# A change to a kernel

A Trainium2 kernel in raw Bass. Each change is traced through the code before it is run; then its result is given, and at the end why.

## The inputs

The reference program's inputs, by name, type and shape:

~~~text
x: float32 [4096, 256]
adj: float32 [4096, 4096]
L0_gnn_W: float32 [256, 256]
L0_gnn_b: float32 [256]
L1_gnn_W: float32 [256, 256]
~~~

## The kernel

This version passes the check below.

~~~python
from contextlib import ExitStack
import concourse.bass as bass
from concourse import mybir
P = 128
N = 4096
F = 256
T = N // P
PAIRS = T // 2
GT = 8
GROUPS = T // GT
WT = 16
SLOTS = GT // 2
KS = 8
CS = 4
KT = F // P
HALF = N // 2
BITS = 32
G = F + 2
F32 = mybir.dt.float32
F32R = mybir.dt.float32r
BF16 = mybir.dt.bfloat16
I32 = mybir.dt.int32
U8 = mybir.dt.uint8
U16 = mybir.dt.uint16
U32 = mybir.dt.uint32
ALU = mybir.AluOpType
ACT = mybir.ActivationFunctionType
LN_EPS = 1e-5
EPS = 1e-10
ATANH_MAX = 0.99999988079071044921875
SERIES_BELOW = 0.25
SERIES = [1.0 / (2 * n + 1) for n in range(9)]
def adj_resnorm(nc, x, adj, w0, bias, w1, out):
    x_rows = x.rearrange("(k w c) f -> w k (c f)", k=KS, c=CS)
    out_rows = out.rearrange("(k w c) f -> k w (c f)", k=KS, c=CS)
    adj_rows = adj.rearrange("(k w c) j -> k c w j", k=KS, c=CS)
    with ExitStack() as ctx:
        def sb(name, shape, dt):
            return ctx.enter_context(nc.sbuf_tensor(name, shape, dt))
        def psum(name, shape, dt):
            return ctx.enter_context(nc.psum_tensor(name, shape, dt))
        def sem(name):
            return ctx.enter_context(nc.semaphore(name))
        feats = sb("feats", [P, T, 2, G], F32R)
        bits = sb("bits", [P, 2, N], U16)
        nodes = sb("nodes", [P, T, F], F32)
        wide = sb("wide", [P, T * G], F32)
        planes = sb("planes", [P, BITS, 2 * P], U16)
        pass0 = sb("pass0", [P, BITS * 2 * P], U16)
        ones_zeros = sb("ones_zeros", [P, 2, BITS, P], F32R)
        w0_sb = sb("w0_sb", [P, KT, F], F32)
        w1_sb = sb("w1_sb", [P, KT, F], F32)
        bias_sb = sb("bias_sb", [P, F], F32)
        ident = sb("ident", [P, P], F32)
        ones_bf = sb("ones_bf", [P, 1], BF16)
        junk = sb("junk", [P, F], F32)
        junk2 = sb("junk2", [P, F], F32)
        stats = sb("stats", [P, GT, 6], F32)
        moments = sb("moments", [P, GT, 2], F32)
        rows_of = {n: sb(n, [P, T], F32) for n in (
            "inv_deg", "mean", "ratio", "mx_ss", "nom_ss", "u_ss")}
        small = {n: sb(n, [P, T], F32) for n in (
            "half", "neg_half", "rstd", "x_norm", "v0", "v1", "v2", "v3", "arg", "fun", "atanh", "gamma1", "scale",
            "ss", "den", "alpha", "mx_norm", "inv_den", "coef", "length", "warm")}
        spread = sb("spread", [P, GROUPS, 2, GT], F32)
        roots = sb("roots", [P, GROUPS, 2, GT], F32)
        exponents = sb("exponents", [P, 2, GT], F32)
        below = sb("below", [P, T], U32)
        mask = pass0[:, 0:N].bitcast(U8).rearrange("p (b j) -> p b j", b=2)
        mask_words = pass0[:, 0:N].bitcast(I32).rearrange("p (b j) -> p b j", b=2)
        colsum = pass0[:, N:N + N // 2].bitcast(I32)
        colsum_bytes = pass0[:, N:N + N // 2].bitcast(U8)
        fold4 = pass0[:, 6144:7168].bitcast(I32)
        fold2 = pass0[:, 7168:7680].bitcast(I32)
        packed = pass0[:, 7680:8192].bitcast(I32).rearrange("p (b j) -> p b j", b=2)
        packed_f32 = pass0[:, 7680:8192].bitcast(F32).rearrange("p (b j) -> p b j", b=2)
        planes_of = [planes[:, :, :], pass0[:, :].rearrange("p (s i) -> p s i", s=BITS)]
        scratch = planes[:, :, :].rearrange("p b i -> p (b i)")
        xT = scratch[:, 0:2 * 2 * F].bitcast(F32).rearrange("p (b f) -> p b f", b=2)
        hid = scratch[:, 4 * F:8 * F].bitcast(F32).rearrange("p (b f) -> p b f", b=2)
        x_ring = nodes[:, 0:2 * CS, :]
        counts = pass0[:, 0:N].bitcast(BF16)
        x1_ring = pass0[:, 0:N].bitcast(F32).rearrange("p (b f) -> p b f", b=GT)
        x1T = pass0[:, 6144:7168].bitcast(F32).rearrange("p (b f) -> p b f", b=2)
        chunks = wide[:, 0:4 * HALF].rearrange("p (q j) -> p q j", q=4)
        x_again = wide[:, 0:T * F].rearrange("p (t f) -> p t f", t=T)
        mx = x_again
        sums = wide[:, :].rearrange("p (t g) -> p t g", t=T)
        p_rows = psum("p_rows", [P, 2, 512], F32)
        p_dense = psum("p_dense", [P, 2, 512], F32)
        p_bits = psum("p_bits", [P, 512], F32)
        p_sums = psum("p_sums", [P, 2, 512], F32)
        p_deg = psum("p_deg", [P, 512], F32)
        w_landed = sem("w_landed")
        x_landed = [sem(f"x_landed{i}") for i in range(2)]
        xa_landed = [sem(f"xa_landed{i}") for i in range(GROUPS)]
        adj_landed = [sem(f"adj_landed{i}") for i in range(4)]
        const_ready = sem("const_ready")
        x_transposed = sem("x_transposed")
        xT_stored = sem("xT_stored")
        dense_done = sem("dense_done")
        split_step = sem("split_step")
        chunk_masked = sem("chunk_masked")
        fold_step = sem("fold_step")
        packed_ready = sem("packed_ready")
        bytes_counted = sem("bytes_counted")
        bits_transposed = sem("bits_transposed")
        bits_stored = sem("bits_stored")
        unpacked = sem("unpacked")
        converted = sem("converted")
        product_done = sem("product_done")
        sums_stored = sem("sums_stored")
        counts_ready = sem("counts_ready")
        deg_done = sem("deg_done")
        wait_passed = sem("wait_passed")
        x1_ready = sem("x1_ready")
        mx_stored = sem("mx_stored")
        feats_ready = sem("feats_ready")
        nom_ss_done = sem("nom_ss_done")
        hid_ready = sem("hid_ready")
        hi_done = sem("hi_done")
        step = sem("step")
        square_arg = sem("square_arg")
        pow_arg = sem("pow_arg")
        pow_done = sem("pow_done")
        act_arg = sem("act_arg")
        act_done = sem("act_done")
        warmed = sem("warmed")
        u_ss_done = sem("u_ss_done")
        rows_out = sem("rows_out")
        out_stored = sem("out_stored")
        block = ctx.enter_context(nc.Block())
        @block.sync
        def _(sp):
            sp.dma_start(w0_sb[:, :, :], w0.rearrange("(k p) n -> p k n", p=P)).then_inc(w_landed, 16)
            sp.dma_start(bias_sb[:, :], bias.rearrange("(a n) -> a n", a=1).broadcast_to((P, F))).then_inc(w_landed, 16)
            sp.dma_start(w1_sb[:, :, :], w1.rearrange("(k p) n -> p k n", p=P)).then_inc(w_landed, 16)
            with sp.Fori(0, KS) as k:
                for c in range(CS):
                    for h in range(2):
                        q = 2 * (c % 2) + h
                        sp.wait_ge(chunk_masked, 2 * CS * k + 2 * c + h + 1)
                        sp.dma_start(chunks[:, q, :], adj_rows[bass.ds(k, 1), c, :, h * HALF:(h + 1) * HALF])\
                            .then_inc(adj_landed[q], 16)
            for g in range(GROUPS):
                sp.wait_ge(chunk_masked, 4 + 2 * T - GROUPS + g + 1)
                sp.dma_start(x_again[:, GT * g:GT * (g + 1), :].rearrange("p (k c) f -> p k (c f)", c=CS),
                             x_rows[:, GT // CS * g:GT // CS * (g + 1), :]).then_inc(xa_landed[g], 16)
            with sp.Fori(0, GROUPS) as g:
                for h in range(2):
                    k = 2 * g + h
                    sp.wait_ge(rows_out, k + 1)
                    sp.dma_start(out_rows[bass.ds(k, 1), :, :],
                                 nodes[:, bass.ds(CS * k, CS), :].rearrange("p c f -> p (c f)"))\
                        .then_inc(out_stored, 16)
            sp.wait_ge(out_stored, 16 * KS)
        @block.gpsimd
        def _(pool):
            pool.memset(ident[:, :], 0.0).then_inc(const_ready, 1)
            pool.wait_ge(const_ready, 1)
            pool.affine_select(out=ident[:, :], in_=ident[:, :], compare_op=ALU.not_equal, fill=1.0, base=0,
                               pattern=[[-1, P]], channel_multiplier=1).then_inc(const_ready, 1)
            pool.memset(ones_bf[:, :], 1.0).then_inc(const_ready, 1)
            pool.memset(small["half"][:, :], 0.5)
            pool.memset(small["neg_half"][:, :], -0.5)
            pool.memset(exponents[:, 0, :], -0.5)
            pool.memset(exponents[:, 1, :], 0.5)
            pool.memset(colsum, 0)
            pool.memset(feats[:, :, 0, F + 1:G].bitcast(F32), 1.0)
            pool.memset(feats[:, :, 1, F + 1:G].bitcast(F32), 0.0).then_inc(const_ready, 1)
            pool.wait_ge(const_ready, 4)
            pool.sem_inc(bytes_counted, 2)
            with pool.Fori(0, PAIRS) as v:
                for b in range(2):
                    pool.wait_ge(chunk_masked, 4 + 4 * v + 2 * b + 2)
                    pool.wait_ge(bytes_counted, 2 + 2 * v + b)
                    pool.tensor_tensor(colsum, colsum, mask_words[:, b, :], ALU.add)\
                        .then_inc(bytes_counted, 1)
            def power(n, exponent, width):
                pool.wait_ge(pow_arg, n + 1)
                pool.tensor_tensor(small["v1"][:, 0:width], small["v0"][:, 0:width], exponent[:, 0:width], ALU.pow)\
                    .then_inc(pow_done, 1)
            for q in range(GROUPS):
                pool.wait_ge(pow_arg, q + 1)
                pool.tensor_tensor(roots[:, q, :, :], spread[:, q, :, :], exponents[:, :, :], ALU.pow)\
                    .then_inc(pow_done, 1)
            for q in range(T // WT):
                power(GROUPS + q, small["half"], WT)
            with pool.Fori(0, GROUPS) as g:
                power(GROUPS + T // WT + 3 * g, small["half"], 2 * GT)
                power(GROUPS + T // WT + 3 * g + 1, small["half"], GT)
                power(GROUPS + T // WT + 3 * g + 2, small["neg_half"], GT)
        @block.scalar
        def _(act):
            def load_x(k, par):
                act.dma_start(x_ring[:, par * CS:(par + 1) * CS, :].rearrange("p c f -> p (c f)"),
                              x_rows[:, bass.ds(k, 1), :]).then_inc(x_landed[par], 16)
            act.sem_inc(nom_ss_done, 1)
            act.sem_inc(u_ss_done, 1)
            act.sem_inc(warmed, 1)
            act.sem_inc(mx_stored, 4)
            load_x(0, 0)
            load_x(1, 1)
            def store_xT(n, b, dst=xT):
                act.wait_ge(x_transposed, n + 1)
                act.wait_ge(dense_done, n + 1)
                act.activation(dst[:, b, :], p_rows[:, b, 0:F], ACT.Copy).then_inc(xT_stored, 1)
            def high_part(n, b):
                act.wait_ge(hid_ready, 2 + n + 1)
                act.activation(feats[:, bass.ds(n, 1), 0, 0:F], hid[:, b, :], ACT.Copy).then_inc(hi_done, 1)
            def chunk(kk, last):
                for par in range(2):
                    for c in range(CS):
                        n = 8 * kk + 4 * par + c
                        if not (last and par == 1 and c == CS - 1):
                            store_xT(n + 1, (c + 1) % 2)
                        high_part(n, c % 2)
                        if c == CS - 2 and not last:
                            act.wait_ge(x_landed[par], 16 * (kk + 1))
                            load_x(2 * kk + 2 + par, par)
            def store_bits(v):
                act.wait_ge(bits_transposed, 2 + 2 * v + 2)
                act.activation(bits[:, :, bass.ds(2 * P * v, 2 * P)],
                               p_bits[:, 0:2 * P].bitcast(U16).rearrange("p (i h) -> p h i", h=2),
                               ACT.Copy).then_inc(bits_stored, 1)
            store_xT(0, 0)
            with act.Fori(0, KS // 4) as kk:
                chunk(kk, False)
            store_bits(0)
            for kk in range(KS // 4, KS // 2):
                chunk(kk, kk == KS // 2 - 1)
            def convert(v, b, buf=0):
                act.wait_ge(unpacked, v + 1)
                act.wait_ge(product_done, 2 * v + b + 1)
                act.activation(ones_zeros[:, b, :, :], planes_of[buf][:, :, b * P:(b + 1) * P], ACT.Copy)\
                    .then_inc(converted, 1)
            def store_sums(n, dst, src):
                act.wait_ge(product_done, 2 + n + 1)
                act.activation(dst, src, ACT.Copy).then_inc(sums_stored, 1)
            def store0(s, b):
                store_sums(2 * s + b, nodes[:, bass.ds(2 * s + b, 1), :], p_sums[:, b, 0:F])
            def store1(s, b):
                act.wait_ge(product_done, 2 + T + 2 * s + b + 1)
                act.wait_ge(nom_ss_done, 2 * s + b + 1)
                act.activation(junk[:, :], p_sums[:, b, 0:F], ACT.Square,
                               accum_out=rows_of["nom_ss"][:, bass.ds(2 * s + b, 1)]).then_inc(nom_ss_done, 1)
                act.wait_ge(nom_ss_done, 2 * s + b + 2)
                store_sums(T + 2 * s + b, sums[:, bass.ds(2 * s + b, 1), :], p_sums[:, b, 0:G])
            convert(0, 0)
            with act.Fori(0, PAIRS - 1) as s:
                convert(s, 1)
                store_bits(s + 1)
                convert(s + 1, 0)
                store0(s, 0)
                store0(s, 1)
            convert(PAIRS - 1, 1)
            store0(PAIRS - 1, 0)
            store0(PAIRS - 1, 1)
            def function(n, which, following, width=GT):
                act.wait_ge(act_arg, n + 1)
                act.activation(small["fun"][:, 0:width], small["arg"][:, 0:width], which).then_inc(act_done, 1)
                act.wait_ge(warmed, n + 1)
                act.activation(small["warm"][:, 0:1], small["half"][:, 0:1], following).then_inc(warmed, 1)
            def rows_of_group(q, served, last=False):
                for i in range(GT):
                    t = GT * q + i
                    b = i % 2
                    if not (last and i == GT - 1):
                        store_xT(T + t + 1, (b + 1) % 2, x1T)
                    act.wait_ge(dense_done, 2 + T + t + 1)
                    act.activation(mx[:, bass.ds(t, 1), :], p_dense[:, b, 0:F], ACT.Copy).then_inc(mx_stored, 1)
                    act.wait_ge(mx_stored, 4 + 2 * t)
                    act.activation(junk[:, :], p_dense[:, b, 0:F], ACT.Square,
                                   accum_out=rows_of["mx_ss"][:, bass.ds(t, 1)]).then_inc(mx_stored, 1)
                    if i in served:
                        function(*served[i])
            store_xT(T, 0, x1T)
            rows_of_group(0, {})
            rows_of_group(1, {})
            rows_of_group(2, {1: (0, ACT.Ln, ACT.Tanh, T)})
            rows_of_group(3, {3: (1, ACT.Tanh, ACT.Tanh, WT)}, last=True)
            convert(PAIRS, 0)
            function(T // WT, ACT.Tanh, ACT.Ln, WT)
            convert(PAIRS, 1)
            def functions(g, piece):
                base = 1 + T // WT + 4 * g
                if piece == 0:
                    function(base, ACT.Ln, ACT.Tanh)
                    function(base + 1, ACT.Tanh, ACT.Ln)
                if piece == 1:
                    function(base + 2, ACT.Ln, ACT.Tanh)
                if piece == 2:
                    act.wait_ge(square_arg, g + 1)
                    for i in range(GT):
                        t = GT * g + i
                        act.wait_ge(u_ss_done, t + 1)
                        act.activation(junk2[:, :], sums[:, bass.ds(t, 1), 0:F], ACT.Square,
                                       accum_out=rows_of["u_ss"][:, bass.ds(t, 1)]).then_inc(u_ss_done, 1)
                    function(base + 3, ACT.Tanh, ACT.Ln)
            def products(g, with_functions=True, first=False, last=False):
                for slot in range(SLOTS):
                    s = SLOTS * g + slot
                    if not (first and slot == 0):
                        convert(PAIRS + s, 1, slot % 2)
                    if with_functions and slot > 0:
                        functions(g - 1, slot - 1)
                    if not (last and slot == SLOTS - 1):
                        convert(PAIRS + s + 1, 0, (slot + 1) % 2)
                    store1(s, 0)
                    store1(s, 1)
            products(0, False, first=True)
            with act.Fori(1, GROUPS - 1) as g:
                products(g)
            products(GROUPS - 1, last=True)
            for piece in range(SLOTS - 1):
                functions(GROUPS - 1, piece)
        @block.tensor
        def _(pe):
            pe.sem_inc(dense_done, 2)
            pe.sem_inc(bits_transposed, 2)
            pe.sem_inc(product_done, 2)
            pe.wait_ge(const_ready, 4)
            pe.wait_ge(w_landed, 48)
            def transpose_rows(rows, b):
                for k in range(KT):
                    last = pe.transpose(p_rows[:, b, k * P:(k + 1) * P], rows[:, k * P:(k + 1) * P], ident[:, :])
                last.then_inc(x_transposed, 1)
            def dense(n, b, rows_T, w):
                pe.wait_ge(xT_stored, n + 1)
                for k in range(KT):
                    last = pe.matmul(p_dense[:, b, 0:F], rows_T[:, b, k * P:(k + 1) * P], w[:, k, :],
                                     start=(k == 0), stop=(k == KT - 1))
                last.then_inc(dense_done, 1)
            def features(kk, last=False):
                for c in range(2 * CS):
                    if c % CS == CS - 1 and not (last and c > CS):
                        nxt = (c + 1) // CS % 2
                        pe.wait_ge(x_landed[nxt], 16 * (kk + (2 if nxt == 0 else 1)))
                    if not (last and c == 2 * CS - 1):
                        transpose_rows(x_ring[:, (c + 1) % (2 * CS), :], (c + 1) % 2)
                    pe.wait_ge(hid_ready, 2 * CS * kk + c + 1)
                    dense(2 * CS * kk + c, c % 2, xT, w0_sb)
            def transpose_bits(v):
                pe.wait_ge(packed_ready, 2 * v + 2)
                pe.wait_ge(bits_stored, v + 1)
                for b in range(2):
                    pe.transpose(p_bits[:, b * P:(b + 1) * P], packed_f32[:, b, :], ident[:, :])\
                        .then_inc(bits_transposed, 1)
            pe.wait_ge(x_landed[0], 16)
            transpose_rows(x_ring[:, 0, :], 0)
            with pe.Fori(0, KS // 4) as kk:
                features(kk)
            transpose_bits(0)
            for kk in range(KS // 4, KS // 2):
                features(kk, last=kk == KS // 2 - 1)
            def product_part(b, width, tiles):
                for t in tiles:
                    plane = 8 * (t % CS) + t // CS
                    for part in range(2):
                        last = pe.matmul(p_sums[:, b, 0:width], ones_zeros[:, b, plane, :],
                                         feats[:, t, part, 0:width],
                                         start=(t == 0 and part == 0),
                                         stop=(t == T - 1 and part == 1))
                return last
            def product(n, b, width):
                pe.wait_ge(converted, n + 1)
                pe.wait_ge(sums_stored, n + 1)
                product_part(b, width, range(T)).then_inc(product_done, 1)
            pe.wait_ge(split_step, 2 + T)
            with pe.Fori(0, PAIRS - 2) as s:
                transpose_bits(s + 1)
                for b in range(2):
                    product(2 * s + b, b, F)
            transpose_bits(PAIRS - 1)
            product(T - 4, 0, F)
            pe.wait_ge(counts_ready, 1)
            by_tile = counts.rearrange("p (k w c) -> p k w c", k=KS, c=CS)
            for k in range(KS):
                for c in range(CS):
                    last = pe.matmul(p_deg[:, CS * k + c:CS * k + c + 1], by_tile[:, k, :, c], ones_bf[:, :],
                                     start=True, stop=True)
            last.then_inc(deg_done, 1)
            product(T - 3, 1, F)
            product(T - 2, 0, F)
            product(T - 1, 1, F)
            def x1_dense(q, last=False):
                for i in range(GT):
                    t = GT * q + i
                    if not (last and i == GT - 1):
                        pe.wait_ge(x1_ready, t + 2)
                        transpose_rows(x1_ring[:, (i + 1) % GT, :], (i + 1) % 2)
                    pe.wait_ge(mx_stored, 2 * t + 2)
                    dense(T + t, i % 2, x1T, w1_sb)
            pe.wait_ge(x1_ready, 1)
            transpose_rows(x1_ring[:, 0, :], 0)
            with pe.Fori(0, GROUPS - 1) as q:
                x1_dense(q)
            x1_dense(GROUPS - 1, last=True)
            for first, end in ((0, WT), (WT, T - GT), (T - GT, T)):
                for b in range(2):
                    if first == 0:
                        pe.wait_ge(converted, T + b + 1)
                        pe.wait_ge(sums_stored, T + b + 1)
                    pe.wait_ge(feats_ready, end)
                    last = product_part(b, G, range(first, end))
                    if end == T:
                        last.then_inc(product_done, 1)
            with pe.Fori(1, PAIRS) as s:
                for b in range(2):
                    product(T + 2 * s + b, b, G)
        @block.vector
        def _(dve):
            dve.sem_inc(chunk_masked, 4)
            dve.sem_inc(hid_ready, 2)
            dve.sem_inc(split_step, 2)
            dve.sem_inc(bits_stored, 1)
            dve.sem_inc(sums_stored, 2)
            dve.wait_ge(w_landed, 48)
            def split(n, b):
                lo = feats[:, bass.ds(n, 1), 1, 0:F]
                hi = feats[:, bass.ds(n, 1), 0, 0:F]
                dve.wait_ge(hi_done, n + 1)
                dve.tensor_tensor(lo, hid[:, b, :], hi.bitcast(F32), ALU.subtract).then_inc(split_step, 1)
            def hidden(n, b):
                dve.wait_ge(dense_done, 2 + n + 1)
                dve.wait_ge(split_step, n + 1)
                dve.tensor_tensor(hid[:, b, :], p_dense[:, b, 0:F], bias_sb[:, :], ALU.add).then_inc(hid_ready, 1)
            def mask_half(v, b, h):
                if h == 0:
                    dve.wait_ge(bytes_counted, 2 * v + b + 1)
                dve.wait_ge(adj_landed[2 * b + h], 16 * (v + 1))
                dve.tensor_scalar(mask[:, b, h * HALF:(h + 1) * HALF], chunks[:, 2 * b + h, :], 0.0, None,
                                  ALU.not_equal).then_inc(chunk_masked, 1)
            def fold(v, b):
                n = 2 * v + b
                words = mask_words[:, b, :]
                dve.wait_ge(chunk_masked, 4 + 2 * n + 2)
                dve.scalar_tensor_tensor(out=fold4, in0=words[:, 512:1024], scalar=4, in1=words[:, 0:512],
                                         op0=ALU.logical_shift_left, op1=ALU.bitwise_or).then_inc(fold_step, 1)
                dve.wait_ge(fold_step, 2 * n + 1)
                dve.scalar_tensor_tensor(out=fold2, in0=fold4[:, 256:512], scalar=2, in1=fold4[:, 0:256],
                                         op0=ALU.logical_shift_left, op1=ALU.bitwise_or).then_inc(fold_step, 1)
                dve.wait_ge(fold_step, 2 * n + 2)
                dve.wait_ge(bits_transposed, n + 1)
                dve.scalar_tensor_tensor(out=packed[:, b, :], in0=fold2[:, 128:256], scalar=1, in1=fold2[:, 0:128],
                                         op0=ALU.logical_shift_left, op1=ALU.bitwise_or).then_inc(packed_ready, 1)
            def pack(v, b):
                mask_half(v, b, 0)
                mask_half(v, b, 1)
                fold(v, b)
            def unpack(v, rows):
                dve.wait_ge(bits_stored, 1 + v + 1)
                unpack_rows(v, rows)
            def unpack_rows(v, rows, buf=0, ahead=1):
                if not isinstance(v, int) or v > 0:
                    dve.wait_ge(converted, 2 * (v - ahead + 1))
                for h in range(2):
                    for s in range(16):
                        last = dve.tensor_scalar(planes_of[buf][:, 16 * h + s, :], bits[:, h, rows], s, 1,
                                                 ALU.logical_shift_right, ALU.bitwise_and)
                last.then_inc(unpacked, 1)
            with dve.Fori(0, 2) as v:
                hidden(T // 2 * v, 0)
                for i in range(T // 2):
                    n = T // 2 * v + i
                    if i < T // 2 - 1:
                        hidden(n + 1, (i + 1) % 2)
                    split(n, i % 2)
                    if i % 8 == 1:
                        mask_half(v, i // 8, 0)
                    if i % 8 == 4:
                        mask_half(v, i // 8, 1)
                    if i % 8 == 6:
                        fold(v, i // 8)
            dve.wait_ge(split_step, 2 + T)
            unpack(0, bass.ds(0, 2 * P))
            with dve.Fori(0, PAIRS - 2) as s:
                pack(s + 2, 0)
                unpack(s + 1, bass.ds(2 * P * (s + 1), 2 * P))
                pack(s + 2, 1)
            dve.wait_ge(bytes_counted, 2 + T)
            dve.tensor_copy(counts, colsum_bytes).then_inc(counts_ready, 1)
            unpack(PAIRS - 1, bass.ds(2 * P * (PAIRS - 1), 2 * P))
            class Steps:
                base, made = 0, 0
            def link(ins):
                Steps.made += 1
                ins.then_inc(step, 1)
                dve.wait_ge(step, Steps.base + Steps.made)
            def settle():
                dve.sem_inc(wait_passed, 1)
            class Asked:
                pow, act = 0, 0
            class Rows:
                width = T
            def sm(n):
                return small[n][:, 0:Rows.width]
            def ts(dst, a, s1, s2, op0, op1=None):
                if op1 is None:
                    link(dve.tensor_scalar(sm(dst), sm(a), s1, None, op0))
                else:
                    link(dve.tensor_scalar(sm(dst), sm(a), s1, s2, op0, op1))
            def tt(dst, a, b, op=ALU.mult):
                link(dve.tensor_tensor(sm(dst), sm(a), sm(b), op))
            def recip(dst, a):
                link(dve.reciprocal(sm(dst), sm(a)))
            def power(meanwhile=lambda: None):
                dve.sem_inc(pow_arg, 1)
                Asked.pow += 1
                meanwhile()
                dve.wait_ge(pow_done, Asked.pow)
                settle()
            def ask_function():
                dve.sem_inc(act_arg, 1)
                Asked.act += 1
            def await_function():
                dve.wait_ge(act_done, Asked.act)
                settle()
            def norm_of(dst, sum_of_squares, meanwhile=lambda: None):
                ts("v0", sum_of_squares, EPS * EPS, None, ALU.max)
                power(meanwhile)
                link(dve.tensor_copy(sm(dst), sm("v1")))
            def norm_from(dst, factor, length):
                tt("v2", factor, length)
                link(dve.scalar_tensor_tensor(out=sm("v2"), in0=sm("v2"), scalar=-1.0, in1=sm("v2"), op0=ALU.mult,
                                              op1=ALU.max))
                ts(dst, "v2", EPS, None, ALU.max)
            def atanh_of(a, meanwhile=lambda: None):
                ts("v1", a, ATANH_MAX, None, ALU.min)
                ts("v2", "v1", -1.0, 1.0, ALU.mult, ALU.add)
                ts("v3", "v1", 1.0, None, ALU.add)
                recip("v2", "v2")
                tt("arg", "v3", "v2")
                ask_function()
                tt("v2", "v1", "v1")
                ts("v3", "v2", SERIES[-1], None, ALU.mult)
                for c in SERIES[-2:0:-1]:
                    link(dve.scalar_tensor_tensor(out=sm("v3"), in0=sm("v3"), scalar=c, in1=sm("v2"), op0=ALU.add,
                                                  op1=ALU.mult))
                link(dve.scalar_tensor_tensor(out=sm("v3"), in0=sm("v3"), scalar=SERIES[0], in1=sm("v1"), op0=ALU.add,
                                              op1=ALU.mult))
                link(dve.tensor_scalar(below[:, 0:Rows.width], sm("v1"), SERIES_BELOW, None, ALU.is_lt))
                meanwhile()
                await_function()
                ts("atanh", "fun", 0.5, None, ALU.mult)
                settle()
                link(dve.copy_predicated(sm("atanh"), below[:, 0:Rows.width], sm("v3")))
            def row(t):
                return nodes[:, bass.ds(t, 1), :].rearrange("p a f -> p (a f)")
            def stats_of(q, residual):
                for i in range(GT):
                    last = residual(GT * q + i)
                link(last)
                settle()
                for i in range(GT):
                    last = dve.bn_stats(stats[:, i, :], row(GT * q + i))
                link(last)
                settle()
                for i in range(GT):
                    last = dve.bn_aggr(moments[:, i, :], stats[:, i, :])
                link(last)
            dve.wait_ge(deg_done, 1)
            link(dve.reciprocal(rows_of["inv_deg"][:, :], p_deg[:, 0:T]))
            def residual0(g):
                dve.wait_ge(xa_landed[g], 16)
                dve.wait_ge(sums_stored, 2 + GT * (g + 1))
                stats_of(g, lambda t: dve.scalar_tensor_tensor(
                    out=row(t), in0=row(t), scalar=rows_of["inv_deg"][:, bass.ds(t, 1)],
                    in1=x_again[:, bass.ds(t, 1), :].rearrange("p a f -> p (a f)"), op0=ALU.mult, op1=ALU.add))
                dve.tensor_scalar(spread[:, g, 1, :], moments[:, :, 1], float(F), 1e-38, ALU.mult,
                                  ALU.max)
                link(dve.tensor_scalar(spread[:, g, 0, :], moments[:, :, 1], LN_EPS, None, ALU.add))
                group = bass.ds(GT * g, GT)
                link(dve.tensor_copy(rows_of["mean"][:, group], moments[:, :, 0]))
                dve.sem_inc(pow_arg, 1)
            def x1_row(t, dst):
                return dve.tensor_scalar(dst, row(t), rows_of["mean"][:, bass.ds(t, 1)],
                                         roots[:, t // GT, 0, t % GT:t % GT + 1], ALU.subtract, ALU.mult)
            def x1_rows(q, half):
                dve.wait_ge(pow_done, q + 1)
                if q > 0:
                    dve.wait_ge(x_transposed, T + GT * (q - 1) + (half + 1) * GT // 2)
                settle()
                for i in range(half * GT // 2, (half + 1) * GT // 2):
                    x1_row(GT * q + i, x1_ring[:, i, :]).then_inc(x1_ready, 1)
            def x1_lengths():
                by_group = small["x_norm"][:, :].rearrange("p (g i) -> p g i", g=GROUPS)
                link(dve.tensor_tensor(by_group, roots[:, :, 1, :], roots[:, :, 0, :], ALU.mult))
                ts("x_norm", "x_norm", EPS, None, ALU.max)
                atanh_of("x_norm", lambda: unpack_rows(PAIRS, bass.ds(0, 2 * P)))
                recip("v1", "x_norm")
                link(dve.tensor_tensor(rows_of["ratio"][:, :], sm("v1"), sm("atanh"), ALU.mult))
            def weigh(q, meanwhile=lambda: None):
                group = bass.ds(WT * q, WT)
                dve.wait_ge(mx_stored, 4 + 2 * WT * (q + 1))
                settle()
                link(dve.tensor_copy(sm("ss"), rows_of["mx_ss"][:, group]))
                norm_of("mx_norm", "ss", meanwhile)
                link(dve.tensor_tensor(sm("arg"), sm("mx_norm"), rows_of["ratio"][:, group], ALU.mult))
                ask_function()
                ts("v2", "mx_norm", EPS, None, ALU.is_gt)
                recip("v1", "mx_norm")
                tt("v2", "v1", "v2")
                await_function()
                tt("v1", "fun", "v2")
                tt("v2", "v1", "v1")
                tt("v2", "v2", "ss")
                ts("v2", "v2", -1.0, 1.0, ALU.mult, ALU.add)
                recip("v2", "v2")
                ts("v2", "v2", 2.0, 1e-15, ALU.mult, ALU.max)
                tt("scale", "v1", "v2")
                for i in range(WT):
                    last = dve.tensor_scalar(feats[:, bass.ds(WT * q + i, 1), 0, 0:F], mx[:, bass.ds(WT * q + i, 1), :],
                                             small["scale"][:, i:i + 1], None, ALU.mult)
                link(last)
                ts("gamma1", "v2", 1.0, None, ALU.subtract)
                link(dve.tensor_scalar(feats[:, group, 0, F], sm("gamma1"), 1.0, None, ALU.mult))
                link(dve.tensor_tensor(feats[:, group, 1, F], sm("gamma1"), feats[:, group, 0, F].bitcast(F32),
                                       ALU.subtract))
            def low_parts(q):
                for i in range(WT):
                    t = WT * q + i
                    dve.scalar_tensor_tensor(
                        out=feats[:, bass.ds(t, 1), 1, 0:F], in0=mx[:, bass.ds(t, 1), :],
                        scalar=small["scale"][:, i:i + 1], in1=feats[:, bass.ds(t, 1), 0, 0:F].bitcast(F32),
                        op0=ALU.mult, op1=ALU.subtract).then_inc(feats_ready, 1)
            def in_loop(body, first, end, steps, powers, functions):
                base, pows, acts = Steps.base + Steps.made, Asked.pow, Asked.act
                with dve.Fori(first, end) as q:
                    Steps.base, Steps.made = base + steps * (q - first), 0
                    Asked.pow, Asked.act = pows + powers * (q - first), acts + functions * (q - first)
                    body(q)
                    assert Steps.made <= steps, Steps.made
                    if Steps.made < steps:
                        dve.sem_inc(step, steps - Steps.made)
                turns = end - first
                Steps.base, Steps.made = base + steps * turns, 0
                Asked.pow, Asked.act = pows + powers * turns, acts + functions * turns
            Rows.width = GT
            residual0(0)
            residual0(1)
            x1_rows(0, 0)
            x1_rows(0, 1)
            residual0(2)
            x1_rows(1, 0)
            x1_rows(1, 1)
            residual0(3)
            x1_rows(2, 0)
            x1_rows(2, 1)
            Asked.pow = GROUPS
            dve.wait_ge(pow_done, GROUPS)
            Rows.width = T
            x1_lengths()
            Rows.width = WT
            def last_x1_rows():
                x1_rows(3, 0)
                x1_rows(3, 1)
            weigh(0, last_x1_rows)
            weigh(1, lambda: low_parts(0))
            low_parts(1)
            Rows.width = GT
            def midpoint(g):
                dve.wait_ge(sums_stored, 2 + T + GT * (g + 1))
                dve.wait_ge(nom_ss_done, 1 + GT * (g + 1))
                settle()
                group = bass.ds(GT * g, GT)
                dve.tensor_copy(sm("ss"), rows_of["nom_ss"][:, group])
                dve.tensor_copy(sm("alpha"), sums[:, group, F + 1])
                link(dve.tensor_copy(sm("den"), sums[:, group, F]))
                ts("v0", "den", 0.0, None, ALU.is_ge)
                ts("v0", "v0", 2.0, -1.0, ALU.mult, ALU.add)
                link(dve.scalar_tensor_tensor(out=sm("v1"), in0=sm("den"), scalar=-1.0, in1=sm("den"), op0=ALU.mult,
                                              op1=ALU.max))
                ts("v1", "v1", EPS, None, ALU.max)
                tt("v1", "v1", "v0")
                recip("inv_den", "v1")
                tt("v2", "inv_den", "inv_den")
                tt("v2", "v2", "ss")
                ts("v2", "v2", -1.0, 1.0, ALU.mult, ALU.add)
                ts("v0", "v2", EPS, None, ALU.max)
                link(dve.tensor_scalar(small["v0"][:, GT:2 * GT], sm("ss"), 1e-38, None, ALU.max))
                power()
                link(dve.tensor_copy(sm("length"), small["v1"][:, GT:2 * GT]))
                ts("v1", "v1", 1.0, None, ALU.add)
                recip("v1", "v1")
                tt("coef", "inv_den", "v1")
                norm_from("x_norm", "coef", "length")
                atanh_of("x_norm")
                tt("arg", "atanh", "alpha")
                ask_function()
                recip("v1", "x_norm")
                tt("coef", "coef", "v1")
                await_function()
                tt("coef", "coef", "fun")
            def rectified(g):
                norm_from("x_norm", "coef", "length")
                atanh_of("x_norm")
                recip("v1", "x_norm")
                tt("v1", "v1", "atanh")
                tt("coef", "coef", "v1")
                for i in range(GT):
                    nom = sums[:, bass.ds(GT * g + i, 1), 0:F]
                    last = dve.tensor_scalar(nom, nom, small["coef"][:, i:i + 1], 0.0, ALU.mult, ALU.max)
                last.then_inc(square_arg, 1)
            def mapped(g):
                dve.wait_ge(u_ss_done, 1 + GT * (g + 1))
                settle()
                link(dve.tensor_copy(sm("v2"), rows_of["u_ss"][:, bass.ds(GT * g, GT)]))
                norm_of("arg", "v2")
                ask_function()
                recip("v2", "arg")
                await_function()
                tt("coef", "fun", "v2")
                stats_of(g, residual_of(g))
                link(dve.tensor_scalar(sm("v0"), moments[:, :, 1], LN_EPS, None, ALU.add))
                power()
                link(dve.tensor_copy(sm("rstd"), sm("v1")))
            def residual_of(g):
                turns = iter(range(GT))
                return lambda t: dve.scalar_tensor_tensor(
                    out=row(t), in0=sums[:, bass.ds(t, 1), 0:F].rearrange("p a f -> p (a f)"),
                    scalar=small["coef"][:, (i := next(turns)):i + 1], in1=row(t), op0=ALU.mult, op1=ALU.add)
            def last_norm(g):
                for i in range(GT):
                    last = dve.tensor_scalar(row(GT * g + i), row(GT * g + i), moments[:, i, 0:1],
                                             small["rstd"][:, i:i + 1], ALU.subtract, ALU.mult)
                    if i % CS == CS - 1:
                        last.then_inc(rows_out, 1)
            pieces = [midpoint, rectified, mapped, last_norm]
            def unpack_for(g, slot):
                s = SLOTS * g + slot + 2
                unpack_rows(PAIRS + s, bass.ds(2 * P * s, 2 * P), slot % 2, 2)
            def group_turn(g, last=False):
                for slot in range(SLOTS):
                    if not (last and slot >= SLOTS - 2):
                        unpack_for(g, slot)
                    pieces[slot](g - 1)
            unpack_rows(PAIRS + 1, bass.ds(2 * P, 2 * P), 1, 2)
            for slot in range(SLOTS):
                unpack_for(0, slot)
                for i in range(GT):
                    last = x1_row(GT * slot + i, row(GT * slot + i))
            link(last)
            in_loop(group_turn, 1, GROUPS - 1, 96, 3, 4)
            group_turn(GROUPS - 1, last=True)
            for piece in pieces:
                piece(GROUPS - 1)
_INS = ["x", "adj", "L0_gnn_W", "L0_gnn_b", "L1_gnn_W"]
def kernel(**inputs):
    import numpy as _np
    import concourse.bacc as _bacc
    from concourse import mybir as _mybir
    from concourse.bass_utils import run_bass_kernel_spmd as _run
    nc = _bacc.Bacc("TRN2", target_bir_lowering=False, num_devices=1, dynamic_dma_scratch_size=512)
    arrays, args = {}, []
    for name in _INS:
        a = _np.ascontiguousarray(inputs[name])
        arrays[f"in_{name}_dram"] = a
        args.append(nc.dram_tensor(f"in_{name}_dram", a.shape, _mybir.dt.from_np(a.dtype), kind="ExternalInput").ap())
    args.append(nc.dram_tensor("out_0_dram", (N, F), F32, kind="ExternalOutput").ap())
    adj_resnorm(nc, *args)
    r = _run(nc, [arrays], core_ids=[0])
    return r.results[0]["out_0_dram"]
~~~

## The check

Each version is built for the chip and then run in the instruction-level simulator with its race detector on. The run must end, and the outputs must be finite and agree with the reference within bounds. A version can fail by a data race, a semaphore race, a deadlock, NaN or inf, wrong values, a read of memory that it has not written, or a refusal by the build. The simulator fills memory that was never written with NaN and refuses most reads of bytes that still belong to an earlier tile.

## Change 1, to the kernel above

~~~diff
--- before.py
+++ after.py
@@ -8,6 +8,7 @@
 PAIRS = T // 2
 GT = 8
 GROUPS = T // GT
+RING = 4
 WT = 16
 SLOTS = GT // 2
 KS = 8
@@ -75,10 +76,9 @@
         packed = pass0[:, 7680:8192].bitcast(I32).rearrange("p (b j) -> p b j", b=2)
         packed_f32 = pass0[:, 7680:8192].bitcast(F32).rearrange("p (b j) -> p b j", b=2)
         planes_of = [planes[:, :, :], pass0[:, :].rearrange("p (s i) -> p s i", s=BITS)]
-        scratch = planes[:, :, :].rearrange("p b i -> p (b i)")
-        xT = scratch[:, 0:2 * 2 * F].bitcast(F32).rearrange("p (b f) -> p b f", b=2)
-        hid = scratch[:, 4 * F:8 * F].bitcast(F32).rearrange("p (b f) -> p b f", b=2)
-        x_ring = nodes[:, 0:2 * CS, :]
+        x_ring = nodes[:, 0:RING * CS, :]
+        xT = nodes[:, RING * CS:RING * CS + 2, :]
+        hid = nodes[:, RING * CS + 2:RING * CS + 4, :]
         counts = pass0[:, 0:N].bitcast(BF16)
         x1_ring = pass0[:, 0:N].bitcast(F32).rearrange("p (b f) -> p b f", b=GT)
         x1T = pass0[:, 6144:7168].bitcast(F32).rearrange("p (b f) -> p b f", b=2)
@@ -92,7 +92,7 @@
         p_sums = psum("p_sums", [P, 2, 512], F32)
         p_deg = psum("p_deg", [P, 512], F32)
         w_landed = sem("w_landed")
-        x_landed = [sem(f"x_landed{i}") for i in range(2)]
+        x_landed = [sem(f"x_landed{i}") for i in range(RING)]
         xa_landed = [sem(f"xa_landed{i}") for i in range(GROUPS)]
         adj_landed = [sem(f"adj_landed{i}") for i in range(4)]
         const_ready = sem("const_ready")
@@ -199,8 +199,8 @@
             act.sem_inc(u_ss_done, 1)
             act.sem_inc(warmed, 1)
             act.sem_inc(mx_stored, 4)
-            load_x(0, 0)
-            load_x(1, 1)
+            for par in range(RING):
+                load_x(par, par)
             def store_xT(n, b, dst=xT):
                 act.wait_ge(x_transposed, n + 1)
                 act.wait_ge(dense_done, n + 1)
@@ -208,32 +208,33 @@
             def high_part(n, b):
                 act.wait_ge(hid_ready, 2 + n + 1)
                 act.activation(feats[:, bass.ds(n, 1), 0, 0:F], hid[:, b, :], ACT.Copy).then_inc(hi_done, 1)
-            def chunk(kk, last):
-                for par in range(2):
+            def chunks_of_x(kk, pars, load=True, last=False):
+                for par in pars:
                     for c in range(CS):
-                        n = 8 * kk + 4 * par + c
-                        if not (last and par == 1 and c == CS - 1):
-                            store_xT(n + 1, (c + 1) % 2)
+                        n = CS * (RING * kk + par) + c
+                        if not (last and par == RING - 1 and c >= CS - 2):
+                            store_xT(n + 2, c % 2)
                         high_part(n, c % 2)
-                        if c == CS - 2 and not last:
+                        if c == CS - 2 and load:
                             act.wait_ge(x_landed[par], 16 * (kk + 1))
-                            load_x(2 * kk + 2 + par, par)
+                            load_x(RING * (kk + 1) + par, par)
+            def convert(v, b, buf=0):
+                act.wait_ge(unpacked, v + 1)
+                act.wait_ge(product_done, 2 * v + b + 1)
+                act.activation(ones_zeros[:, b, :, :], planes_of[buf][:, :, b * P:(b + 1) * P], ACT.Copy)\
+                    .then_inc(converted, 1)
             def store_bits(v):
                 act.wait_ge(bits_transposed, 2 + 2 * v + 2)
                 act.activation(bits[:, :, bass.ds(2 * P * v, 2 * P)],
                                p_bits[:, 0:2 * P].bitcast(U16).rearrange("p (i h) -> p h i", h=2),
                                ACT.Copy).then_inc(bits_stored, 1)
             store_xT(0, 0)
-            with act.Fori(0, KS // 4) as kk:
-                chunk(kk, False)
+            store_xT(1, 1)
+            chunks_of_x(0, range(RING))
             store_bits(0)
-            for kk in range(KS // 4, KS // 2):
-                chunk(kk, kk == KS // 2 - 1)
-            def convert(v, b, buf=0):
-                act.wait_ge(unpacked, v + 1)
-                act.wait_ge(product_done, 2 * v + b + 1)
-                act.activation(ones_zeros[:, b, :, :], planes_of[buf][:, :, b * P:(b + 1) * P], ACT.Copy)\
-                    .then_inc(converted, 1)
+            chunks_of_x(1, range(3), load=False)
+            convert(0, 0)
+            chunks_of_x(1, range(3, RING), load=False, last=True)
             def store_sums(n, dst, src):
                 act.wait_ge(product_done, 2 + n + 1)
                 act.activation(dst, src, ACT.Copy).then_inc(sums_stored, 1)
@@ -246,7 +247,6 @@
                                accum_out=rows_of["nom_ss"][:, bass.ds(2 * s + b, 1)]).then_inc(nom_ss_done, 1)
                 act.wait_ge(nom_ss_done, 2 * s + b + 2)
                 store_sums(T + 2 * s + b, sums[:, bass.ds(2 * s + b, 1), :], p_sums[:, b, 0:G])
-            convert(0, 0)
             with act.Fori(0, PAIRS - 1) as s:
                 convert(s, 1)
                 store_bits(s + 1)
@@ -332,14 +332,17 @@
                                      start=(k == 0), stop=(k == KT - 1))
                 last.then_inc(dense_done, 1)
             def features(kk, last=False):
-                for c in range(2 * CS):
-                    if c % CS == CS - 1 and not (last and c > CS):
-                        nxt = (c + 1) // CS % 2
-                        pe.wait_ge(x_landed[nxt], 16 * (kk + (2 if nxt == 0 else 1)))
-                    if not (last and c == 2 * CS - 1):
-                        transpose_rows(x_ring[:, (c + 1) % (2 * CS), :], (c + 1) % 2)
-                    pe.wait_ge(hid_ready, 2 * CS * kk + c + 1)
-                    dense(2 * CS * kk + c, c % 2, xT, w0_sb)
+                for par in range(RING):
+                    for c in range(CS):
+                        n = CS * (RING * kk + par) + c
+                        final = last and par == RING - 1
+                        if c == CS - 1 and not final:
+                            nxt = (par + 1) % RING
+                            pe.wait_ge(x_landed[nxt], 16 * (kk + (2 if nxt == 0 else 1)))
+                        if not (final and c == CS - 1):
+                            transpose_rows(x_ring[:, (CS * par + c + 1) % (RING * CS), :], (c + 1) % 2)
+                        pe.wait_ge(hid_ready, n + 1)
+                        dense(n, c % 2, xT, w0_sb)
             def transpose_bits(v):
                 pe.wait_ge(packed_ready, 2 * v + 2)
                 pe.wait_ge(bits_stored, v + 1)
@@ -348,11 +351,9 @@
                         .then_inc(bits_transposed, 1)
             pe.wait_ge(x_landed[0], 16)
             transpose_rows(x_ring[:, 0, :], 0)
-            with pe.Fori(0, KS // 4) as kk:
-                features(kk)
+            features(0)
             transpose_bits(0)
-            for kk in range(KS // 4, KS // 2):
-                features(kk, last=kk == KS // 2 - 1)
+            features(1, last=True)
             def product_part(b, width, tiles):
                 for t in tiles:
                     plane = 8 * (t % CS) + t // CS
@@ -459,21 +460,20 @@
                         last = dve.tensor_scalar(planes_of[buf][:, 16 * h + s, :], bits[:, h, rows], s, 1,
                                                  ALU.logical_shift_right, ALU.bitwise_and)
                 last.then_inc(unpacked, 1)
-            with dve.Fori(0, 2) as v:
-                hidden(T // 2 * v, 0)
-                for i in range(T // 2):
-                    n = T // 2 * v + i
-                    if i < T // 2 - 1:
-                        hidden(n + 1, (i + 1) % 2)
-                    split(n, i % 2)
-                    if i % 8 == 1:
-                        mask_half(v, i // 8, 0)
-                    if i % 8 == 4:
-                        mask_half(v, i // 8, 1)
-                    if i % 8 == 6:
-                        fold(v, i // 8)
-            dve.wait_ge(split_step, 2 + T)
-            unpack(0, bass.ds(0, 2 * P))
+            hidden(0, 0)
+            for n in range(T):
+                if n < T - 1:
+                    hidden(n + 1, (n + 1) % 2)
+                split(n, n % 2)
+                v, i = n // (T // 2), n % (T // 2)
+                if i % 8 == 2:
+                    mask_half(v, i // 8, 0)
+                if i % 8 == 4:
+                    mask_half(v, i // 8, 1)
+                if i % 8 == 6:
+                    fold(v, i // 8)
+                if n == 20:
+                    unpack(0, bass.ds(0, 2 * P))
             with dve.Fori(0, PAIRS - 2) as s:
                 pack(s + 2, 0)
                 unpack(s + 1, bass.ds(2 * P * (s + 1), 2 * P))
~~~

### Trace

1. The diff in order.
- `RING = 4` is added.
- `xT` and `hid` leave `planes`. `x_ring` becomes `nodes` 0 to 15, `xT` 16 and 17, `hid` 18 and 19.
- `x_landed` grows from two to four semaphores, and the scalar queue starts four loads.
- `chunks_of_x` replaces `chunk`: it stores row n+2 instead of n+1. `convert(0, 0)` moves before the last chunk of x.
- PE `features` walks four slots and is called twice instead of looped.
- The vector loop is unrolled. The first mask half moves from i%8==1 to 2, `unpack(0, ...)` moves to n == 20, and `wait_ge(split_step, 2 + T)` goes.

2. Shapes and space. `nodes` is [P, 32, 256] F32, so rows 16 to 19 exist, and `xT[:, b, k*P:(k+1)*P]` and `hid[:, b, :]` keep the shape and dtype F32 they had. No SBUF or PSUM tensor grows. The engines touching these views are TensorE (reading), ScalarE and VectorE, all on SBUF, so every operand is legal.

3. Ring loads. Before the loop, chunks 0 to 3 land in slots 0 to 3. At n=2, ACT waits `x_landed[0] >= 16` and loads chunk 4 into rows 0 to 3. Could PE still be reading row 3? ACT has just passed `store_xT(4, 0)`, which waits `x_transposed >= 5`, so rows 0 to 4 are transposed. At n=14, slot 3 (rows 12 to 15) is reloaded after `store_xT(16)`, which waits 17: rows 0 to 16 are done. No overwrite is early.

4. Landing waits on PE. The first wait is slot 0 at 16. In `features(0)` at n=3, 7 and 11, PE waits slots 1, 2 and 3 at 16. At n=15, nxt is 0 and the value is 16*2 = 32, the second load of slot 0. In `features(1)` at n=19, 23 and 27, slots 1 to 3 are awaited at 32; n=31 waits for nothing. Each slot has two DMAs, the second issued only after ACT saw 16, so no partial mix of two transfers can meet a wait. The DMA page of the Trainium skill says only the full count proves landing and warns of DMAs in flight sharing a semaphore; here they never overlap.

5. `xT` reuse. `store_xT(n+2, n%2)` overwrites the buffer of row n. It waits `dense_done >= n+3`; the start is 2 and dense 0 to n make n+3, so the reader has finished. For n=0: PE transposes rows 0 and 1, dense(0) gives 3, row 2 gives `x_transposed` 3, and the store runs. At n=29, row 31 is stored; n=30 and 31 are skipped by `c >= CS - 2`. That makes 32 stores, and `store_xT(T, 0, x1T)` continues at 33.

6. `p_rows` banks. PE transposes row n+2 into bank n%2 after dense(n), which waited `xT_stored >= n+1`; ACT's read of row n is over. Bank sharing between PE and ACT is excluded.

7. Can storing two ahead deadlock? ACT at step n needs transpose(n+2) and dense(n). Dense(n) needs `hid_ready >= n+1`, meaning hidden(n-2). That needs split(n-4), hence high_part(n-4), long issued. High_part(n) then needs hidden(n), which needs dense(n) and split(n-2), served by high_part(n-2). Nothing in the chain asks for high_part(n) first.

8. The join at 15 and 16. ACT at n=15 waits `x_transposed >= 18`, row 17, which PE transposes only after `transpose_bits(0)`. That waits `packed_ready >= 2`, from `fold(0, 1)` at vector n=14. The fold stands behind hidden(15), needing dense(15), and split(14), needing high_part(14). Dense(15) precedes `transpose_bits(0)` on PE, and high_part(14) precedes `store_xT(17)` on ACT. All move on: bits go out, row 17 follows, ACT does high_part(15) and `store_bits(0)` at `bits_transposed >= 4`.

9. Vector n=20. `unpack(0)` waits `bits_stored >= 2`. The sole pending supplier is `store_bits(0)`, which needs hidden(15) but nothing past vector n=20. The next `store_bits(1)` comes after `convert(0, 1)`, which waits `unpacked >= 1`, so no later increment can substitute. `planes` now holds neither `xT` nor `hid`, so writing it while rows 21 to 31 are in progress hits nobody.

10. `convert(0, 0)` follows n=27 on ACT. Its `unpacked >= 1` comes from vector n=20, and `product_done >= 1` from the initial 2. ACT reaching n=27 needed hidden(27), so the vector queue is already past 20. It writes `ones_zeros`, read only after PE's `converted >= 1`. The second unpack waits 2, so it also needs `convert(0, 1)`.

11. Masks and folds. Order per (v, b) remains half 0, half 1, fold, at i%8 = 2, 4, 6. Fold(0,0) at n=6 waits `chunk_masked >= 6`: 4 + 2. Fold(1,0) at n=22 waits `bits_transposed >= 3`, met by the first transpose of pair 0. Mask(1,0,0) at n=18 waits `bytes_counted >= 3`, the pool's first add, while fold(0,0)'s read was awaited through `fold_step`. Fold(1,1) at n=30 gives `packed_ready` 4 for `transpose_bits(1)`.

12. The removed `split_step` wait. Who relied on it? The old unpack overwrote `hid`, now elsewhere. `feats` low parts are read by PE, which retains `pe.wait_ge(split_step, 2 + T)`. Within rows, hidden(n+1) waits `split_step >= n+2`, so split(n-1) has finished with that buffer; split(n) waits `hi_done >= n+1`, and ACT had awaited `hid_ready`. Consumers are covered.

13. `nodes` changes owner at `store0`. Row 0 is written after product 0, row 16 after product 16, row 18 after product 18. Products follow PE's `split_step >= 34`: all splits done, hence all high parts, dense results and transposes. The four final DMA loads were awaited at 32 by PE. Rows 0 to 19 are free in time.

14. Weighing: no fault was found. The riskiest access is the scalar write of `nodes` rows that used to be untouched, together with the early write of `planes` at n=20; PE's retained `split_step` wait closes the first, and the move of `xT` and `hid` closes the second. The forecast is a pass.

Verdict before the run: it passes the check (chance of passing: 93 in 100).

### Result

The version passed the check.

## Why change 1 passed

A near version deadlocked:

~~~text
DeadlockException: Deadlock detected!
simulate(): machine quiescent with 5 timeline(s) still parked — deadlock:
  Core 0: DVE waits for PE, PE waits for DVE.
  The program has branches, so an instruction said to be still to come may never run.
  Core 0: DVE is stuck at I-2586 (EventSemaphore, just before kernel.py:428): dense_done (Sem116) is 18 and must be >= 19. PE I-1461 (Matmult, kernel.py:331) would add 1, but comes 7 instructions after I-1453, where PE is stuck; 31 more instructions would add to it.
[cut]
~~~

From that version to this one:

~~~diff
--- before.py
+++ after.py
@@ -467,9 +467,9 @@
                 split(n, n % 2)
                 v, i = n // (T // 2), n % (T // 2)
-                if i % 8 == 3:
+                if i % 8 == 2:
                     mask_half(v, i // 8, 0)
-                if i % 8 == 5:
+                if i % 8 == 4:
                     mask_half(v, i // 8, 1)
-                if i % 8 == 7:
+                if i % 8 == 6:
                     fold(v, i // 8)
                 if n == 20:
~~~

The rule comes from the code: `fold(0, 1)` must not stand behind a `hidden` whose dense result PE makes only after `transpose_bits(0)`.

PE runs `features(0)`, ending with dense(15), then `transpose_bits(0)`. That waits for `packed_ready` 2, which `fold(0, 1)` supplies, and only afterwards does PE issue dense(16).

The unrolled vector loop issues `hidden(n + 1)` before the fold of trip n. With `if i % 8 == 6`, the fold falls at n = 14, behind `hidden(15)`, which needs `dense_done` 18: the initial 2 plus dense 0 to 15.

The near version folded at `i % 8 == 7`, that is n = 15, behind `hidden(16)`. That needs 2 + 16 + 1 = 19. The message shows exactly this: `dense_done` is 18 and must be 19, and PE's I-1461 would add 1 but lies after I-1453, where PE is stuck. The message as printed does not name PE's semaphore; the `packed_ready` wait in `transpose_bits(0)` is likely.

The old loop skipped `hidden` ahead at the last trip of each half, through `if i < T // 2 - 1`, so `hidden(16)` came after all folds of the first half. The unrolled loop drops that break, so the fold's position now carries the order.

On a chip. No chip run of this version is shown, and a pass in the simulator leaves that open.

The trace in hindsight. The forecast was right. Step 8 decided it: it put `fold(0, 1)` at n = 14 behind `hidden(15)` and showed dense(15) ahead of `transpose_bits(0)` on PE. It did not say that one trip later the fold would follow `hidden(16)` and close a cycle.

Step 14 is false in "`nodes` rows that used to be untouched": the old kernel's `store0` already wrote all 32 rows; what is new is the use, during the dense phase, of rows 8 to 15 in `x_ring` and of rows 16 to 19 as `xT` and `hid`. That step also ranked the storage moves as riskiest, while the near run points to the fold's place.

The remaining recounted values hold. The result shows that the waits of steps 8 to 10 are met in the simulator. No step rested on left-out lines.

To carry over. When a loop with a run-ahead step is unrolled across an old half boundary, check at the former boundary that each producer another engine waits for is issued before any run-ahead wait that the other engine satisfies only after it has received that producer's result.
